# A change to a kernel

A Trainium2 kernel in raw Bass. Each change is traced through the code before it is run; then its result is given, and at the end why.

## The inputs

From the reference program:

~~~python
kernel_name = 'mk_decoder_postln_d1_seqx_r8_d62d4e'
~~~

The reference program's inputs, by name, type and shape:

~~~text
x: float32 [64, 128, 128]
ctx_768: float32 [64, 77, 96]
L0_attn_attention_mask: float32 [4, 128]
L0_attn_rel_embeddings: float32 [64, 128]
L0_attn_Wq: float32 [128, 128]
L0_attn_bq: float32 [128]
L0_attn_Wk: float32 [128, 128]
L0_attn_bk: float32 [128]
L0_attn_Wv: float32 [128, 128]
L0_attn_bv: float32 [128]
L0_attn_Wo: float32 [128, 128]
L0_attn_bo: float32 [128]
L0_attn_ln_scale: float32 [128]
L0_attn_ln_bias: float32 [128]
L0_xattn_W_d2v: float32 [128, 96]
L0_xattn_b_d2v: float32 [128]
L0_xattn_W_img: float32 [128, 128]
L0_xattn_b_img: float32 [128]
L0_xattn_W_txt: float32 [128, 128]
L0_xattn_b_txt: float32 [128]
L0_xattn_W_att0: float32 [64, 128]
L0_xattn_b_att0: float32 [64]
L0_xattn_W_att1: float32 [64, 128]
L0_xattn_b_att1: float32 [64]
L0_xattn_W_f1: float32 [512, 256]
L0_xattn_b_f1: float32 [512]
L0_xattn_W_f2: float32 [128, 512]
L0_xattn_b_f2: float32 [128]
L0_ffn_Wg: float32 [4, 128, 4]
L0_ffn_bg: float32 [4, 4]
L0_ffn_W1: float32 [4, 128, 512]
L0_ffn_b1: float32 [4, 512]
L0_ffn_W2: float32 [4, 512, 128]
L0_ffn_b2: float32 [4, 128]
~~~

## The kernel

This version passes the check below. Parts that the changes do not touch are left out, as marked.

~~~python
import math
from contextlib import ExitStack
import numpy as np
import concourse.bass as bass
from concourse import mybir
F32 = mybir.dt.float32
F16 = mybir.dt.float16
BF16 = mybir.dt.bfloat16
ALU = mybir.AluOpType
ACT = mybir.ActivationFunctionType
AX_X = mybir.AxisListType.X
AX_XY = mybir.AxisListType.XY
RMAX = bass.bass_isa.ReduceOp.max
P = 128
B, S, H = 64, 128, 128
NB = 4
NBLK = B // NB
TOK = NB * S
# ... lines 19 to 23 left out
HG = 4
UNITS = NB * NH // HG
# ... lines 26 to 46 left out
class Count:
    def __init__(self, sem, per, credit=0):
        self.sem, self.per, self.credit = sem, per, credit
    def at(self, i, n):
        return i * self.per + (n + self.credit)
# ... lines 52 to 62 left out
    out, at = [], 0
# ... lines 64 to 68 left out
        at = end
    return out
def hold(eng, spare, sem, value):
    eng.wait_ge(sem, value)
    eng.sem_inc(spare, 1)
# ... lines 74 to 82 left out
def attention_stage(nc, held, dr, X):
    with ExitStack() as ctx:
        def sb(name, shape, dt=F32):
            return ctx.enter_context(nc.sbuf_tensor("a_" + name, shape, dt))
        def bank(name, dt=F32):
            return ctx.enter_context(nc.psum_tensor("a_" + name, [P, 512], dt))
        def sem(name):
            return held.enter_context(nc.semaphore("a_" + name))
        Wq, Wk, Wv, Wo = (sb(n, [P, H]) for n in ("Wq", "Wk", "Wv", "Wo"))
        bq, bk = sb("bq", [P, 1]), sb("bk", [P, 1])
# ... lines 93 to 95 left out
        half = sb("half", [P, NB])
# ... lines 97 to 102 left out
        QH, QL, KH, KL = (sb(n, [P, TOK], F16) for n in ("QH", "QL", "KH", "KL"))
# ... lines 104 to 108 left out
        POS = sb("POS", [P, 2, ROWX, S])
        VN = sb("VN", [P, NB, NH, DH])
        V = sb("V", [P, NB, NH, DH + 1])
        T = sb("T", [P, 3, HG, S])
# ... lines 113 to 118 left out
        XO, XL, R = (sb(n, [P, NB, H]) for n in ("XO", "XL", "R"))
        st = sb("st", [P, NB, 6])
        mv = sb("mv", [P, NB, 2])
        rstd = sb("rstd", [P, NB])
        flat = POS[:, :, :, :].rearrange("p f x r -> p (f x r)")
# ... lines 124 to 156 left out
        t_ok = Count(sem("t_ok"), UNITS, credit=2)
# ... lines 158 to 166 left out
        x_ok = Count(sem("x_ok"), 2)
        r_ok = Count(sem("r_ok"), 1, credit=1)
        link_s = Count(sem("link"), 7, credit=1)
        var_ok = Count(sem("var_ok"), 2)
        rstd_ok = Count(sem("rstd_ok"), 2)
        spare_pool, spare_dve, spare_sp = sem("spare_pool"), sem("spare_dve"), sem("spare_sp")
        block = ctx.enter_context(nc.Block())
        c2p_col, p2c_col = position_buckets()
        loads = [(dr["rel"], rel), (dr["Wk"], Wk[:, :]), (dr["bk"].rearrange("(p a) -> p a", a=1), bk[:, :])]
# ... lines 176 to 437 left out
        def _(act):
# ... lines 439 to 464 left out
            def exponentials(i, u):
                act.wait_ge(t_ok.sem, t_ok.at(i, u + 1))
                act.wait_ge(et_ps.sem, et_ps.at(i, u - 2))
                for h in range(HG):
                    last = act.activation(E[:, u % 3, h, :], T[:, u % 3, h, :], ACT.Exp, bias=nm[:, u % 3, h:h + 1],
                                          scale=-1.0)
# ... lines 471 to 513 left out
        def _(dve):
# ... lines 515 to 715 left out
                            evacuate(i, 1, c)
                    if u == UNITS + TAIL - 1:
                        output_sum(i)
            body(0, first=True)
            with dve.Fori(1, NBLK - 1) as i:
                body(i)
# ... lines 722 to 727 stand in the diff
MAGIC = 12582912.0
FFN = 512
# ... lines 730 to 736 stand in the diff
            return ctx.enter_context(nc.sbuf_tensor("b_" + name, shape, dt))
        def bank(name, dt=F32):
            return ctx.enter_context(nc.psum_tensor("b_" + name, [P, 2048 // mybir.dt.size(dt)], dt))
        def sem(name):
            used.append(ctx.enter_context(nc.semaphore("b_" + name)))
            return used[-1]
        VIS = sb("VIS", [P, B, CTX])
        IMG = sb("IMG", [P, B, CTX])
        KT = [VIS, sb("KT1", [P, B, CTX])]
        shape = {"d2v": (P, 1, DIN), "img": (P, 1, H), "txt": (P, 1, H), "att0": (H // 2, 1, H),
                 "att1": (H // 2, 1, H), "f1": (P, OC, 2 * H), "f2": (P, 1, FFN)}
        def views(tile, dt):
            flat, at, out = tile[:, :, :].rearrange("p b c -> p (b c)"), 0, {}
            if dt != F32:
                flat = flat.bitcast(dt)
            for n in QUANT:
                m, c, k = shape[n]
                out[n] = flat[0:m, at:at + c * k].rearrange("p (c k) -> p c k", c=c)
# ... lines 755 to 757 left out
        QT = {"d2v": sb("QTd2v", [P, 1, P], BF16), "img": sb("QTimg", [P, 1, P], BF16),
              "txt": sb("QTtxt", [P, 1, P], BF16), "att0": sb("QTatt0", [P, 1, P], BF16),
              "att1": sb("QTatt1", [P, 1, P], BF16), "f1": sb("QTf1", [P, 2, FFN], BF16),
              "f2": sb("QTf2", [P, OC, P], BF16)}
        col = {n: sb("c" + n, [P, 1]) for n in ("d2v", "img", "txt", "att0", "att1")}
        bf1 = sb("bf1", [P, OC])
        att_all = sb("att_all", [P, 2, H // 2])
        bf2_all = sb("bf2_all", [P, H])
        wsum = sb("wsum", [P, 7])
        wscale, whalf, wneg = (sb(n, [P, 7]) for n in ("wscale", "whalf", "wneg"))
        ones = sb("ones", [P, P])
        identb = sb("identb", [P, P], BF16)
        ident = sb("ident", [P, P])
        QN = ("ctx", "vis", "img", "x", "cat", "h")
# ... lines 772 to 778 stand in the diff
        r32 = sb("r32", [P, 4, TOK])
        qb = sb("qb", [P, 4, TOK], BF16)
        qT = sb("qT", [P, 4, TOK], BF16)
        FU = sb("FU", [P, 4, NB, S])
        T = sb("T", [P, 4, NB, CTX])
        A = sb("A", [P, 4, NB, CTX])
        AT = sb("AT", [P, 4, NB, S])
# ... lines 786 to 788 left out
        QF = IMG[:, :, :].rearrange("p b d -> p (b d)").bitcast(BF16)[:, 0:B * S].rearrange("p (b s) -> p b s", b=B)
        HR = KT[0][:, :, :].rearrange("p b d -> p (b d)")[:, 0:2 * OC * TOK].rearrange("p (j c t) -> p j c t", j=2, c=OC)
        QH = KT[1][:, :, :].rearrange("p b d -> p (b d)").bitcast(BF16)[:, 0:2 * OC * TOK]\
            .rearrange("p (j c t) -> p j c t", j=2, c=OC)
        R = AT[:, 0:2, :, :]
        st = sb("st", [P, 2, NB, 6])
        mv = sb("mv", [P, 2, NB, 2])
        rstd = sb("rstd", [P, 2, NB])
        half = sb("half", [P, NB])
        weights, loaded, consts = sem("weights"), sem("loaded"), sem("consts")
        spare_pool, spare_dve, spare_act = sem("spare_pool"), sem("spare_dve"), sem("spare_act")
        bk = [bank(f"b{n}") for n in range(8)]
        loads = []
# ... lines 802 to 816 left out
        with nc.Block() as block:
# ... lines 818 to 821 left out
            def _(sp):
                with nc.allow_non_contiguous_dma(reason="bias columns, once"):
                    for k, (src, dst) in enumerate(loads):
                        sp.dma_start(dst, src).then_inc(weights if k < len(QUANT) else loaded, 16)
            @block.gpsimd
            def _(pool):
                identity(pool, ident[:, :], P, consts, 0)
                pool.memset(ones[:, :], 1.0).then_inc(consts, 1)
                pool.memset(half[:, :], -0.5).then_inc(consts, 1)
                pool.wait_ge(consts, 4)
                pool.tensor_copy(identb[:, :], ident[:, :]).then_inc(consts, 1)
# ... lines 833 to 865 left out
            def _(pe):
                pe.wait_ge(w_sum, 1)
                pe.wait_ge(consts, 5)
                pe.matmul(bk[0][:, 0:7], ones[:, :], wsum[:, :], start=True, stop=True).then_inc(w_tot, 1)
                pe.wait_ge(w_q, 7)
                for t, (name, c, k) in enumerate(tiles):
                    m, n = Wn[name].shape[0], min(P, Wn[name].shape[2] - k * P)
                    if t >= 8:
                        pe.wait_ge(w_cp, t - 7)
                    pe.transpose(bk[t % 8][0:n, 0:m // 2].bitcast(BF16), Wb[name][:, c, k * P:k * P + n],
                                 identb[0:m, 0:m]).then_inc(w_ps, 1)
            @block.scalar
            def _(act):
                for t, (name, c, k) in enumerate(tiles):
                    m, n = Wn[name].shape[0], min(P, Wn[name].shape[2] - k * P)
                    dst = QT[name][0:n, k, c * P:c * P + m]
                    act.wait_ge(w_ps, t + 1)
                    src = bk[t % 8][0:n, 0:m // 2].bitcast(BF16)
                    if m < P:
                        act.activation(QT[name][0:n, 0, m:2 * m], src, ACT.Copy)
                    act.activation(dst, src, ACT.Copy).then_inc(w_cp, 1)
        def amax(block, q, src, w=None, more=()):
            red, tot, chain = sem(f"red{q}"), sem(f"tot{q}"), sem(f"qchain{q}")
            @block.gpsimd
            def _(pool):
                pool.wait_ge(red, 1)
                pool.partition_all_reduce(gm[:, q:q + 1], am[:, q:q + 1], P, RMAX).then_inc(tot, 1)
# ... lines 893 to 911 left out
        def linear_pass(tag, q, src, src_rows, width, transposed, weight, dst):
            r_ok, q_ok, t_ps, t_ok, m_ps = (Count(sem(tag + n), 4) for n in ("r_ok", "q_ok", "t_ps", "t_ok", "m_ps"))
            m_ok = Count(sem(tag + "m_ok"), 4, credit=4)
            cols = NB * width
            with nc.Block() as block:
                @block.vector
                def _(dve):
                    with dve.Fori(0, NBLK // 4) as i:
                        for j in range(4):
                            hold(dve, spare_dve, m_ok.sem, m_ok.at(i, j - 3))
                            dve.tensor_scalar(r32[0:src_rows, j, 0:cols].rearrange("p (b d) -> p b d", b=NB),
                                              src[0:src_rows, bass.ds((i * 4 + j) * NB, NB), :],
                                              qi[0:src_rows, q:q + 1], MAGIC, ALU.mult, ALU.add).then_inc(r_ok.sem, 1)
                        for j in range(4):
                            dve.wait_ge(r_ok.sem, r_ok.at(i, j + 1))
                            dve.tensor_scalar(qb[0:src_rows, j, 0:cols], r32[0:src_rows, j, 0:cols], MAGIC, 127.0,
                                              ALU.subtract, ALU.min).then_inc(q_ok.sem, 1)
# ... lines 929 to 950 left out
                def _(act):
                    jw = QUANT.index(weight)
                    act.sem_inc(m_ok.sem, m_ok.credit)
                    with act.Fori(0, NBLK // 4) as i:
# ... lines 955 to 961 left out
                        for j in range(4):
                            act.wait_ge(m_ps.sem, m_ps.at(i, j + 1))
                            act.activation(dst[:, bass.ds((i * 4 + j) * NB, NB), :],
                                           bk[4 + j][:, 0:CB4].rearrange("p (b c) -> p b c", b=NB),
                                           ACT.Identity, bias=col[weight][:, :],
                                           scale=sc[:, jw:jw + 1]).then_inc(m_ok.sem, 1)
# ... lines 968 to 976 left out
            def _(dve):
                dve.reduce_sum(avg[:, :], IMG[:, :, :], AX_X).then_inc(avg_ok, 1)
                dve.wait_ge(avg_ok, 1)
                dve.tensor_scalar(avg[:, :], avg[:, :], 1.0 / CTX, None, ALU.mult).then_inc(avg_ok, 1)
                dve.wait_ge(avg_ok, 2)
            amax(block, 2, IMG[:, :, :], w=(3, 4))
        r_ok, q_ok, m_ps = (Count(sem("k_" + n), 4) for n in ("r_ok", "q_ok", "m_ps"))
# ... lines 984 to 1006 left out
            def _(pe):
                with pe.Fori(0, NBLK // 4) as i:
                    for j in range(4):
                        pe.wait_ge(q_ok.sem, q_ok.at(i, j + 1))
                        pe.wait_ge(m_ok.sem, m_ok.at(i, j - 1))
                        at = 3 * (j % 2)
                        for l in range(2):
                            pe.matmul(bk[at + l][:, 0:CB4], QT[f"att{l}"][:, 0, :], qb[:, j, 0:CB4], start=True, stop=True)
                        for b in range(NB):
                            for l in range(2):
                                last = pe.matmul(bk[at + 2][0:CTX, b * H + l * H // 2:b * H + (l + 1) * H // 2],
                                                 qb[:, j, b * CTX:(b + 1) * CTX], QT[f"att{l}"][:, 0, 0:H // 2],
                                                 start=True, stop=True)
                        last.then_inc(m_ps.sem, 1)
            @block.scalar
            def _(act):
                act.sem_inc(m_ok.sem, m_ok.credit)
                with act.Fori(0, NBLK // 4) as i:
                    for j in range(4):
                        at = 3 * (j % 2)
                        act.wait_ge(kv_ok.sem, kv_ok.at(i, j - 3))
                        act.wait_ge(m_ps.sem, m_ps.at(i, j + 1))
                        for l in range(2):
                            act.activation(KB[0:CTX, j, l, :, :],
                                           bk[at + 2][0:CTX, :].rearrange("p (b l d) -> p b l d", b=NB, l=2)[:, :, l, :],
                                           ACT.Identity, scale=sc[0:CTX, 3 + l:4 + l])
                        for l in range(2):
                            last = act.activation(KT[l][:, bass.ds((i * 4 + j) * NB, NB), :],
                                                  bk[at + l][:, 0:CB4].rearrange("p (b c) -> p b c", b=NB),
                                                  ACT.Identity, bias=col[f"att{l}"][:, :], scale=sc[:, 3 + l:4 + l])
                        last.then_inc(m_ok.sem, 1)
# ... lines 1038 to 1041 left out
        r_ok, q_ok, t_ps, t_ok, f_ps, f_ok = (Count(sem("t_" + n), 4) for n in
# ... lines 1043 to 1046 left out
        with nc.Block() as block:
            @block.gpsimd
            def _(pool):
                with pool.Fori(0, NBLK // 4) as i:
                    for l in range(2):
                        for j in range(4):
                            if l == 0:
                                hold(pool, spare_pool, q_ok.sem, q_ok.at(i, j + 1))
                            else:
                                hold(pool, spare_pool, v_ps.sem, v_ps.at(i, j + 1))
                            for d in range(2):
                                last = pool.tensor_copy(KK[0:CTX, j, :, d * H // 2:(d + 1) * H // 2],
                                                        KV[l][0:CTX, bass.ds((i * 4 + j) * NB, NB), :])
                            last.then_inc(kk.sem, 1)
            @block.vector
            def _(dve):
                with dve.Fori(0, NBLK // 4) as i:
# ... lines 1064 to 1071 left out
                    for l in range(2):
# ... lines 1073 to 1091 left out
                        for j in range(4):
# ... lines 1093 to 1098 left out
                            dve.scalar_tensor_tensor(dst, bk[j][:, :], 0.1, src,
                                                     ALU.mult, ALU.add).then_inc(u_ok.sem, 1)
            @block.tensor
            def _(pe):
                with pe.Fori(0, NBLK // 4) as i:
                    for j in range(4):
                        pe.wait_ge(q_ok.sem, q_ok.at(i, j + 1))
# ... lines 1106 to 1108 left out
                        last.then_inc(t_ps.sem, 1)
                    for j in range(4):
                        pe.wait_ge(t_ok.sem, t_ok.at(i, j + 1))
# ... lines 1112 to 1139 left out
            def _(act):
                with act.Fori(0, NBLK // 4) as i:
                    for j in range(4):
                        act.wait_ge(t_ps.sem, t_ps.at(i, j + 1))
                        act.activation(qT[:, j, :], bk[j][:, 0:TOK // 2].bitcast(BF16), ACT.Copy).then_inc(t_ok.sem, 1)
                    for j in range(4):
                        act.wait_ge(f_ps.sem, f_ps.at(i, j + 1))
                        act.activation(FU[:, j, :, :].rearrange("p b s -> p (b s)"), bk[4 + j][:, :], ACT.Identity,
                                       bias=col["txt"][:, :], scale=sc[:, 2:3]).then_inc(f_ok.sem, 1)
                    for l in range(2):
                        for j in range(4):
                            n = 4 * l + j + 1
                            act.wait_ge(su_ok.sem, su_ok.at(i, n))
                            act.activation(A[:, j, :, :], T[:, j, :, :], ACT.Exp, scale=EMB_SCALE).then_inc(e_ok.sem, 1)
                        for j in range(4):
                            n = 4 * l + j + 1
# ... lines 1156 to 1162 stand in the diff
        hm_ok = Count(sem("h_max"), 1)
        def hidden(pe, blk, oc, dst):
            pe.matmul(dst, QT["f1"][:, 0, oc * P:(oc + 1) * P], QF[:, bass.ds(blk * NB, NB), :], start=True, stop=False)
            return pe.matmul(dst, QT["f1"][:, 1, oc * P:(oc + 1) * P],
# ... lines 1167 to 1172 stand in the diff
                dve.tensor_scalar(flat, flat, qi[:, 4:5], MAGIC, ALU.mult, ALU.add).then_inc(quant, 1)
                dve.tensor_scalar(qavg32[:, :], avg[:, :], qi[:, 4:5], MAGIC, ALU.mult, ALU.add).then_inc(quant, 1)
                dve.memset(HM[:, :], -3.0e38).then_inc(quant, 1)
                dve.wait_ge(quant, 3)
                dve.tensor_scalar(QF[:, :, :].rearrange("p b s -> p (b s)"), flat, MAGIC, 127.0,
                                  ALU.subtract, ALU.min).then_inc(quant, 1)
                dve.tensor_scalar(qavg[:, :], qavg32[:, :], MAGIC, 127.0, ALU.subtract, ALU.min).then_inc(quant, 1)
                dve.sem_inc(hr_ok.sem, hr_ok.credit)
                with dve.Fori(0, NBLK // 2) as i:
                    for n in range(2 * OC):
                        dve.wait_ge(h_ps.sem, h_ps.at(i, n + 1))
                        dve.reduce_max(hm[:, n:n + 1], bk[n][:, :], AX_X).then_inc(hr_ok.sem, 1)
                    dve.wait_ge(hr_ok.sem, hr_ok.at(i, 2 * OC))
                    dve.tensor_tensor(HM[:, :], HM[:, :], hm[:, :], ALU.max).then_inc(hm_ok.sem, 1)
                    hold(dve, spare_dve, hm_ok.sem, hm_ok.at(i, 1))
            @block.tensor
            def _(pe):
                pe.wait_ge(quant, 5)
                with pe.Fori(0, NBLK // 2) as i:
                    for n in range(2 * OC):
                        hold(pe, spare_act, hr_ok.sem, hr_ok.at(i, n + 1 - 2 * OC))
                        hidden(pe, i * 2 + n // OC, n % OC, bk[n][:, :]).then_inc(h_ps.sem, 1)
        with nc.Block() as block:
            hv = sem("hv")
            @block.scalar
            def _(act):
                for n in range(2 * OC):
                    act.activation(hm[:, n:n + 1], HM[:, n:n + 1], ACT.Relu, bias=bf1[:, n % OC:n % OC + 1],
                                   scale=sc[:, 5:6]).then_inc(hv, 1)
            @block.vector
# ... lines 1203 to 1220 stand in the diff
                    for n in range(2 * OC):
                        hold(pe, spare_act, hr_ok.sem, hr_ok.at(i, 2 * OC * nxt + n + 1 - OC))
                        blk = ((i + 1) & (NBLK // 2 - 1)) * 2 + n // OC if nxt else n // OC
                        hidden(pe, blk, n % OC, bk[n % OC][:, :]).then_inc(h_ps.sem, 1)
                pe.sem_inc(t_ps.sem, t_ps.credit)
                hidden_chunks(0, 0)
                with pe.Fori(0, NBLK // 2) as i:
                    for j in range(2):
                        pe.wait_ge(q_ok.sem, q_ok.at(i, (j + 1) * OC))
                        for t in range(NB):
                            for oc in range(OC):
                                last = pe.matmul(bk[4 + j][:, t * H:(t + 1) * H], QH[:, j, oc, t * S:(t + 1) * S],
                                                 QT["f2"][:, oc, :], start=oc == 0, stop=oc == OC - 1)
                        last.then_inc(y_ps.sem, 1)
                    hidden_chunks(i, 1)
                    for j in range(2):
                        pe.wait_ge(t_ok.sem, t_ok.at(i, j - 1))
                        pe.wait_ge(n_ok.sem, n_ok.at(i, j + 1))
                        for t in range(NB):
                            last = pe.transpose(bk[6 + j][:, t * S:(t + 1) * S], R[:, j, t, :], ident[:, :])
                        last.then_inc(t_ps.sem, 1)
            @block.scalar
            def _(act):
                def relus(i, nxt):
# ... lines 1245 to 1288 stand in the diff
                        hold(dve, spare_dve, st_ok.sem, st_ok.at(i, n))
                        for t in range(NB):
                            last = dve.bn_aggr(mv[:, j, t, :], st[:, j, t, :])
                        last.then_inc(mv_ok.sem, 1)
                        dve.wait_ge(mv_ok.sem, mv_ok.at(i, n))
# ... lines 1294 to 1313 stand in the diff
        def bank(name, dt=F32):
# ... lines 1315 to 1323 stand in the diff
        bg_all = sb("bg_all", [P, ROUNDS, EXPERTS])
        b2 = sb("b2", [P, EXPERTS])
        ident = sb("ident", [P, P])
        below = sb("below", [P, NB, EXPERTS, EXPERTS])
        euler = sb("euler", [P, NB * EXPERTS])
        Ch, Cl = (sb(n, [P, 2, TOK], F16) for n in ("Ch", "Cl"))
# ... lines 1330 to 1336 left out
        CWB = sb("CWB", [P, 2, EXPERTS, TOK])
        HF = sb("HF", [P, 4, TOK])
        Hh, Hl = (sb(n, [P, 2, OC, TOK], F16) for n in ("Hh", "Hl"))
        ACC = sb("ACC", [P, 2, TOK])
        PR = sb("PR", [P, 2, TOK])
        bH = [bank(f"H{n}") for n in range(4)]
        bY = [bank(f"Y{n}") for n in range(2)]
# ... lines 1344 to 1352 stand in the diff
        LOADS = 16 * len(loads)
        with nc.Block() as block:
            @block.sync
            def _(sp):
                with nc.allow_non_contiguous_dma(reason="small weights and biases, once"):
                    for src, dst in loads:
                        sp.dma_start(dst, src).then_inc(loaded, 16)
            @block.gpsimd
            def _(pool):
                identity(pool, ident[:, :], P, consts, 0)
                pool.memset(below[:, :, :, :], 1.0).then_inc(consts, 1)
                pool.memset(euler[:, :], math.e).then_inc(consts, 1)
                pool.wait_ge(consts, 4)
                pool.affine_select(out=below[:, :, :, :], in_=below[:, :, :, :], compare_op=ALU.is_ge, fill=0.0,
                                   base=-1, pattern=[[0, NB], [1, EXPERTS], [-1, EXPERTS]],
                                   channel_multiplier=0).then_inc(consts, 1)
            @block.vector
# ... lines 1370 to 1376 stand in the diff
                        f, h, l = ((t[tuple([slice(None)] * dims)] for t in (full, hi, lo)))
                        f, h, l = (t.rearrange(flat[dims]) for t in (f, h, l))
                        if stage == 0:
                            ins = dve.tensor_scalar(f, f, WSCALE, None, ALU.mult)
                        elif stage == 1:
                            ins = dve.tensor_copy(h, f)
                        else:
                            ins = dve.tensor_tensor(l, f, h, ALU.subtract)
                        ins.then_inc(chain, 1)
                        n += 1
                    if stage == 0:
                        dve.tensor_scalar(b2[:, :], b2[:, :], WSCALE, None, ALU.mult).then_inc(chain, 1)
                        n += 1
                    dve.wait_ge(chain, n)
        def pairs(name, credit=0):
            return Count(sem(name), 2, credit)
        def groups(name, credit=0):
            return Count(sem(name), GROUPS, credit)
        def chunks(name, credit=0):
# ... lines 1396 to 1398 left out
        rows_in, b_in = Count(sem("rows_in"), 32), Count(sem("b_in"), 2 * 16 * EXPERTS)
        y_ps, p_ok, y_ok = groups("y_ps", credit=1), groups("p_ok", credit=2), groups("y_ok", credit=GROUPS)
        h_ps, hf_ok, hh_ok, hl_ok = (chunks(n, c) for n, c in (("h_ps", 0), ("hf_ok", 0), ("hh_ok", 4), ("hl_ok", 4)))
        route = Count(sem("route"), 2 * 10)
        PASSES = ROUNDS * PAIRED
# ... lines 1404 to 1411 left out
        def up(pe, n, g, f):
# ... lines 1413 to 1417 left out
            pe.matmul(dst, W1l[:, e, cols], Ch[:, j, :], start=False, stop=True).then_inc(h_ps.sem, 1)
        def down(pe, n, g, f):
# ... lines 1420 to 1427 left out
            if f == OC - 1:
                last.then_inc(y_ps.sem, 1)
# ... lines 1430 to 1443 left out
        with nc.Block() as block:
# ... lines 1445 to 1461 left out
            def high_half(act, n, m):
                if not isinstance(n, int):
                    act.wait_ge(h_ps.sem, h_ps.at(n, max(OC, 16 * (m - 1))))
                    act.wait_ge(y_ok.sem, y_ok.at(n, 1 - GROUPS))
                act.activation(Ch[:, m % 2, :], CUR[:, tokens(n, m)], ACT.Copy).then_inc(ch_ok.sem, 1)
            def hidden(act, n, g, f):
                k = g * OC + f
                act.wait_ge(h_ps.sem, h_ps.at(n, k + 1))
                act.wait_ge(hl_ok.sem, hl_ok.at(n, k - 3))
                act.activation(HF[:, k % 4, :], bH[k % 4][:, :], ACT.Gelu_apprx_tanh,
                               bias=b1[:, g % EXPERTS, f:f + 1], scale=1.0 / WSCALE).then_inc(hf_ok.sem, 1)
                if g >= 1 and f == 0:
                    act.wait_ge(y_ps.sem, y_ps.at(n, g - 1))
                act.activation(Hh[:, g % 2, f, :], bH[k % 4][:, :], ACT.Gelu_apprx_tanh,
                               bias=b1[:, g % EXPERTS, f:f + 1], scale=1.0 / WSCALE).then_inc(hh_ok.sem, 1)
# ... lines 1477 to 1483 left out
            def _(act):
                act.sem_inc(hh_ok.sem, hh_ok.credit)
                high_half(act, 0, 0)
                for f in range(OC):
                    hidden(act, 0, 0, f)
                gate_rows_copy(act, 0, 0)
                with act.Fori(0, PASSES) as n:
                    for g in range(1, GROUPS + 1):
                        m, stage = 1 + (g - 1) // EXPERTS, (g - 1) % EXPERTS
                        for f in range(OC):
                            if (stage, f) == (0, 0):
                                high_half(act, n, m)
                            if (stage, f) == (2, 2):
                                gate_rows_copy(act, n, m)
                            hidden(act, n, g, f)
            @block.sync
            def _(sp):
                def spread(n, m):
                    hold(sp, spare_sp, ct_ok.sem, ct_ok.at(n, m + 1))
                    if not isinstance(n, int):
                        hold(sp, spare_sp, b_in.sem, b_in.at(n, 16 * EXPERTS * m))
                        hold(sp, spare_sp, p_ok.sem, p_ok.at(n, EXPERTS * (m - 1)))
                    sp.dma_start(rows[m % 2].rearrange("t e p -> (t e) p"), CWR[:, m % 2, :])\
                        .then_inc(rows_in.sem, 16)
                    hold(sp, spare_sp, rows_in.sem, rows_in.at(n, 16 * (m + 1)))
                    for e in range(EXPERTS):
                        sp.dma_start(CWB[:, m % 2, e, :].rearrange("p (t s) -> p t s", t=NB),
                                     rows[m % 2:m % 2 + 1, :, e, :].to_broadcast([P, NB, P])).then_inc(b_in.sem, 16)
                spread(0, 0)
                with sp.Fori(0, PASSES) as n:
                    for m in (1, 2):
                        spread(n, m)
            @block.gpsimd
            def _(pool):
                def exponentials(n, m):
                    pool.wait_ge(d_ok.sem, d_ok.at(n, m + 1))
                    pool.tensor_tensor(EX[:, :, :].rearrange("p t e -> p (t e)"), euler[:, :],
                                       D[:, :, :].rearrange("p t e -> p (t e)"), ALU.pow).then_inc(ex_ok.sem, 1)
                exponentials(0, 0)
                with pool.Fori(0, PASSES) as n:
                    for m in (1, 2):
                        exponentials(n, m)
            @block.vector
            def _(dve):
                dve.sem_inc(hl_ok.sem, hl_ok.credit)
                dve.sem_inc(p_ok.sem, p_ok.credit)
                dve.sem_inc(y_ok.sem, y_ok.credit)
                def col(t):
                    return t.rearrange("p (t a) -> p t a", a=1).to_broadcast([P, NB, EXPERTS])
                def routing(n, m, part):
# ... lines 1534 to 1541 left out
                    if part == 0:
# ... lines 1543 to 1547 left out
                        dve.tensor_tensor(D[:, :, :], LG[:, :, :], col(mxl[:, :]), ALU.subtract).then_inc(d_ok.sem, 1)
# ... lines 1549 to 1559 left out
                    if part == 3:
                        link(dve.reciprocal(ril[:, :], sml[:, :]))
                        dve.wait_ge(ct_ps.sem, ct_ps.at(n, m))
                        dve.tensor_tensor(CWN[:, :, :], CW[:, :, :], col(ril[:, :]), ALU.mult).then_inc(cw_ok.sem, 1)
# ... lines 1564 to 1567 left out
                def hidden_low(n, g, f):
                    k = g * OC + f
                    dve.wait_ge(hh_ok.sem, hh_ok.at(n, k + 1))
                    if g >= 1 and f == 0:
                        dve.wait_ge(y_ps.sem, y_ps.at(n, g - 1))
# ... lines 1573 to 1600 left out
def output_stage(nc, held, X, CUR, out):
    with ExitStack() as ctx:
        def sb(name, shape, dt=F32):
            return ctx.enter_context(nc.sbuf_tensor("d_" + name, shape, dt))
        def sem(name):
            return held.enter_context(nc.semaphore("d_" + name))
        ident = sb("ident", [P, P])
        half = sb("half", [P, NB])
        CB = sb("CB", [P, 2, TOK])
        R = sb("R", [P, 2, NB, H])
        O = sb("O", [P, 2, NB, H])
        st = sb("st", [P, 2, NB, 6])
        mv = sb("mv", [P, 2, NB, 2])
        rstd = sb("rstd", [P, 2, NB])
        bT = [ctx.enter_context(nc.psum_tensor(f"d_T{n}", [P, 512], F32)) for n in range(2)]
        consts, spare_dve, spare_act = sem("consts"), sem("spare_dve"), sem("spare_act")
        cb_ok, t_ps, x_ok, st_ok, mv_ok, var_ok, rstd_ok, n_ok = (
# ... lines 1618 to 1621 left out
        with nc.Block() as block:
            @block.gpsimd
            def _(pool):
                identity(pool, ident[:, :], P, consts, 0)
                pool.memset(half[:, :], -0.5).then_inc(consts, 1)
                pool.wait_ge(consts, 3)
                with pool.Fori(0, PAIRED) as i:
                    for j in range(2):
                        pool.wait_ge(var_ok.sem, var_ok.at(i, j + 1))
                        pool.tensor_tensor(rstd[:, j, :], rstd[:, j, :], half[:, :], ALU.pow).then_inc(rstd_ok.sem, 1)
            @block.scalar
            def _(act):
                with act.Fori(0, PAIRED) as i:
                    for j in range(2):
                        act.wait_ge(t_ps.sem, t_ps.at(i, j - 1))
                        act.activation(CB[:, j, :], CUR[:, bass.ds((i * 2 + j) * TOK, TOK)], ACT.Copy)\
                            .then_inc(cb_ok.sem, 1)
            @block.tensor
            def _(pe):
                pe.wait_ge(consts, 3)
                pe.sem_inc(t_ps.sem, t_ps.credit)
                with pe.Fori(0, PAIRED) as i:
                    for j in range(2):
                        pe.wait_ge(cb_ok.sem, cb_ok.at(i, j + 1))
                        hold(pe, spare_act, x_ok.sem, x_ok.at(i, j - 1))
                        for t in range(NB):
                            last = pe.transpose(bT[j][:, t * S:(t + 1) * S], CB[:, j, t * S:(t + 1) * S], ident[:, :])
                        last.then_inc(t_ps.sem, 1)
            @block.vector
            def _(dve):
                dve.sem_inc(x_ok.sem, x_ok.credit)
                dve.sem_inc(n_ok.sem, n_ok.credit)
                with dve.Fori(0, PAIRED) as i:
                    for j in range(2):
                        n = j + 1
                        dve.wait_ge(t_ps.sem, t_ps.at(i, n))
                        dve.wait_ge(n_ok.sem, n_ok.at(i, j - 1))
                        dve.tensor_tensor(R[:, j, :, :], bT[j][:, :].rearrange("p (b h) -> p b h", b=NB),
                                          X[:, bass.ds((i * 2 + j) * NB, NB), :], ALU.add).then_inc(x_ok.sem, 1)
                        dve.wait_ge(x_ok.sem, x_ok.at(i, n))
                        for t in range(NB):
                            last = dve.bn_stats(st[:, j, t, :], R[:, j, t, :])
                        last.then_inc(st_ok.sem, 1)
                        hold(dve, spare_dve, st_ok.sem, st_ok.at(i, n))
                        for t in range(NB):
                            last = dve.bn_aggr(mv[:, j, t, :], st[:, j, t, :])
                        last.then_inc(mv_ok.sem, 1)
                        dve.wait_ge(mv_ok.sem, mv_ok.at(i, n))
                        dve.tensor_scalar(rstd[:, j, :], mv[:, j, :, 1], 1e-5, None, ALU.add).then_inc(var_ok.sem, 1)
                    for j in range(2):
                        dve.wait_ge(rstd_ok.sem, rstd_ok.at(i, j + 1))
                        dve.wait_ge(stored[j].sem, stored[j].at(i, 0))
                        for t in range(NB):
                            last = dve.tensor_scalar(O[:, j, t, :], R[:, j, t, :], mv[:, j, t, 0:1],
                                                     rstd[:, j, t:t + 1], ALU.subtract, ALU.mult)
                        last.then_inc(n_ok.sem, 1)
            @block.sync
            def _(sp):
                for j in range(2):
                    sp.sem_inc(stored[j].sem, stored[j].credit)
                with sp.Fori(0, PAIRED) as i:
                    for j in range(2):
                        sp.wait_ge(n_ok.sem, n_ok.at(i, j + 1))
                        sp.dma_start(out_rows[:, bass.ds((i * 2 + j) * NB, NB), :], O[:, j, :, :])\
                            .then_inc(stored[j].sem, 16)
                for j in range(2):
                    sp.wait_ge(stored[j].sem, 16 * (PAIRED + 1))
def build(nc, a, out):
    dr = dict(a)
    for group in ("L0_attn_", "L0_xattn_", "L0_ffn_"):
        dr.update({k[len(group):]: v for k, v in a.items() if k.startswith(group)})
    dr["rel"] = dr["rel_embeddings"]
    with ExitStack() as ctx:
# ... lines 1695 to 1702 stand in the diff
    import concourse.bacc as _bacc
    from concourse import mybir as _mybir
    from concourse.bass_utils import run_bass_kernel_spmd as _run
    nc = _bacc.Bacc("TRN2", target_bir_lowering=False, num_devices=1)
    arrays, aps = {}, {}
    for name, value in inputs.items():
# ... lines 1709 to 1712 left out
    out = nc.dram_tensor("out", (B, S, H), _mybir.dt.float32, kind="ExternalOutput").ap()
# ... lines 1714 to 1716 left out
~~~

## The check

Each version is built for the chip and then run in the instruction-level simulator with its race detector on. The run must end, and the outputs must be finite and agree with the reference within bounds. A version can fail by a data race, a semaphore race, a deadlock, NaN or inf, wrong values, a read of memory that it has not written, or a refusal by the build. The simulator fills memory that was never written with NaN and refuses most reads of bytes that still belong to an earlier tile. The race detector takes semaphore waits and drains, with what follows from them, as order. Queue order serves between TensorE's matmuls and transposes, except in the row-tile case below; on another engine it does not order a compute instruction's write after an earlier compute instruction's read, whatever the distance. It also counts as data races, when nothing orders them, two engines on one PSUM bank and 32-partition quadrant, reads included; two matmuls from different row tiles of one tiling mode into one bank and quadrant; and two Pool instructions in which different Q7 cores both read or both write the same 16 partitions, the cores being counted from each operand's start partition. A wait on an engine's compute instruction covers its earlier compute instructions. Most reads of SBUF or PSUM bytes last written under another tensor's name are refused, padding included.

## Change 1, to the kernel above

~~~diff
--- before.py
+++ after.py
@@ -722,6 +722,16 @@
             body(NBLK - 1, last=True)
             for k in range(len(NORM_STEPS)):
                 norm_step(NBLK - 1, k)
+ROUNDS, EXPERTS = 4, 4
+WSCALE = 256.0
+def expert_weights(SH):
+    n = EXPERTS * FFN
+    flat = SH[:, :]
+    half = flat[:, 2 * n:4 * n].bitcast(F16)
+    full = [flat[:, 0:n], flat[:, n:2 * n]]
+    high = [half[:, 0:n], half[:, n:2 * n]]
+    low = [half[:, 2 * n:3 * n], half[:, 3 * n:4 * n]]
+    return full, high, low
 CTX, DIN = 77, 96
 CB4 = NB * CTX
 PITCH = 80
@@ -730,7 +740,7 @@
 OC = FFN // P
 EMB_SCALE = 1.0 / math.sqrt(H)
 QUANT = ("d2v", "img", "txt", "att0", "att1", "f1", "f2")
-def cross_attention_stage(nc, held, dr, X, CUR):
+def cross_attention_stage(nc, held, dr, X, CUR, SH):
     used = []
     with ExitStack() as ctx:
         def sb(name, shape, dt=F32):
@@ -772,7 +782,7 @@
         am, gm, qs, qi = (sb(n, [P, 6]) for n in ("am", "gm", "qs", "qi"))
         sc = sb("sc", [P, 7])
         C = CUR[:, 0:B * DIN].rearrange("p (b d) -> p b d", b=B)
-        KV = [sb(f"KV{l}", [P, B, H // 2]) for l in range(2)]
+        KV = [SH[:, l * B * H // 2:(l + 1) * B * H // 2].rearrange("p (b d) -> p b d", b=B) for l in range(2)]
         avg = sb("avg", [P, B])
         qavg = sb("qavg", [P, B], BF16)
         qavg32 = sb("qavg32", [P, B])
@@ -1156,7 +1166,15 @@
                             act.wait_ge(at_ps.sem, at_ps.at(i, n))
                             act.activation(AT[0:CTX, j, :, :].rearrange("p b s -> p (b s)"), bk[4 + j][0:CTX, :],
                                            ACT.Copy).then_inc(at_ok.sem, 1)
+        fetched, parts = sem("fetched"), sem("parts")
+        full, high, low = expert_weights(SH)
         with nc.Block() as block:
+            @block.sync
+            def _(sp):
+                sp.dma_start(full[0].rearrange("p (e f) -> p e f", e=EXPERTS), dr["W1"].rearrange("e h f -> h e f"))\
+                    .then_inc(fetched, 16)
+                sp.dma_start(full[1].rearrange("p (e c h) -> p e c h", e=EXPERTS, c=OC),
+                             dr["W2"].rearrange("e (c p) h -> p e c h", p=P)).then_inc(fetched, 16)
             amax(block, 4, FUALL[:, :].rearrange("p (b s) -> p b s", b=B), w=(5,), more=(avg[:, :],))
         quant = sem("quant")
         h_ps, hr_ok = Count(sem("h_ps"), 2 * OC), Count(sem("h_red"), 2 * OC, credit=2 * OC)
@@ -1167,6 +1185,18 @@
                              qavg[:, bass.ds(blk * NB, NB)].rearrange("p (b a) -> p b a", a=1)
                              .to_broadcast([P, NB, S]), start=False, stop=True)
         with nc.Block() as block:
+            @block.gpsimd
+            def _(pool):
+                pool.wait_ge(fetched, 32)
+                for w in full:
+                    pool.tensor_scalar(w, w, WSCALE, 1.0, ALU.mult, ALU.mult).then_inc(parts, 1)
+                pool.wait_ge(parts, 2)
+                for w, hi in zip(full, high):
+                    pool.tensor_copy(hi, w).then_inc(parts, 1)
+                pool.wait_ge(parts, 4)
+                for w, hi, lo in zip(full, high, low):
+                    pool.tensor_tensor(lo, w, hi, ALU.subtract).then_inc(parts, 1)
+                pool.wait_ge(parts, 6)
             @block.vector
             def _(dve):
                 flat = FUALL[:, :]
@@ -1203,18 +1233,30 @@
             def _(dve):
                 dve.wait_ge(hv, 2 * OC)
             amax(block, 5, hm[:, :].rearrange("p (a c) -> p a c", a=1), w=(6,))
-        h_ps, hr_ok, r_ok, q_ok = (Count(sem("y_" + n), 2 * OC, credit=c) for n, c in
-                                   (("h_ps", 0), ("hr_ok", OC), ("r_ok", 0), ("q_ok", 0)))
-        y_ps, s_ok, x_ok, st_ok, mv_ok, var_ok, rstd_ok, n_ok = (
-            Count(sem("y_" + n), 2) for n in ("y_ps", "s_ok", "x_ok", "st_ok", "mv_ok", "var_ok", "rstd_ok", "n_ok"))
-        t_ps, t_ok, xw_ok = (Count(sem("y_" + n), 2, credit=2) for n in ("t_ps", "t_ok", "xw_ok"))
+        h_ps, hr_ok, q_ok = (Count(sem("y_" + n), 2 * OC, credit=c) for n, c in
+                             (("h_ps", 0), ("hr_ok", OC), ("q_ok", 0)))
+        y_ps, st_ok, mv_ok, var_ok, rstd_ok, nb_ok, n_ok, xf_ok = (
+            Count(sem("y_" + n), 2) for n in ("y_ps", "st_ok", "mv_ok", "var_ok", "rstd_ok", "nb_ok", "n_ok", "xf_ok"))
+        t_ps, t_ok, xw_ok, s_ok = (Count(sem("y_" + n), 2, credit=2) for n in ("t_ps", "t_ok", "xw_ok", "s_ok"))
+        folded = sem("y_folded")
+        XF = T[:, :, :, :].rearrange("p j b c -> p (j b c)")[:, 0:2 * TOK].rearrange("p (j b h) -> p j b h", j=2, b=NB)
+        nb = sb("nb", [P, 2, NB])
+        hscale, hbias = sb("hscale", [P, 1]), sb("hbias", [P, OC])
         with nc.Block() as block:
             @block.gpsimd
             def _(pool):
                 with pool.Fori(0, NBLK // 2) as i:
                     for j in range(2):
+                        hold(pool, spare_pool, s_ok.sem, s_ok.at(i, j - 1))
+                        pool.tensor_tensor(XF[:, j, :, :], X[:, bass.ds((i * 2 + j) * NB, NB), :],
+                                           bf2_all[:, :].rearrange("p (a h) -> p a h", a=1).to_broadcast([P, NB, H]),
+                                           ALU.add).then_inc(xf_ok.sem, 1)
+                    for j in range(2):
                         pool.wait_ge(var_ok.sem, var_ok.at(i, j + 1))
                         pool.tensor_tensor(rstd[:, j, :], rstd[:, j, :], half[:, :], ALU.pow).then_inc(rstd_ok.sem, 1)
+                    for j in range(2):
+                        hold(pool, spare_pool, n_ok.sem, n_ok.at(i, j + 1))
+                        pool.tensor_copy(X[:, bass.ds((i * 2 + j) * NB, NB), :], R[:, j, :, :]).then_inc(xw_ok.sem, 1)
             @block.tensor
             def _(pe):
                 def hidden_chunks(i, nxt):
@@ -1245,44 +1287,45 @@
                     for n in range(2 * OC):
                         j, oc = n // OC, n % OC
                         act.wait_ge(h_ps.sem, h_ps.at(i, 2 * OC * nxt + n + 1))
-                        act.activation(HR[:, j, oc, :], bk[oc][:, :], ACT.Relu, bias=bf1[:, oc:oc + 1],
-                                       scale=sc[:, 5:6]).then_inc(hr_ok.sem, 1)
+                        act.activation(HR[:, j, oc, :], bk[oc][:, :], ACT.Relu, bias=hbias[:, oc:oc + 1],
+                                       scale=hscale[:, :]).then_inc(hr_ok.sem, 1)
                 act.sem_inc(t_ok.sem, t_ok.credit)
-                act.sem_inc(xw_ok.sem, xw_ok.credit)
                 act.sem_inc(hr_ok.sem, hr_ok.credit)
+                act.wait_ge(folded, 2)
                 relus(0, 0)
                 with act.Fori(0, NBLK // 2) as i:
                     relus(i, 1)
                     for j in range(2):
+                        act.wait_ge(nb_ok.sem, nb_ok.at(i, j + 1))
+                        for t in range(NB):
+                            last = act.activation(R[:, j, t, :], R[:, j, t, :], ACT.Identity,
+                                                  bias=nb[:, j, t:t + 1], scale=rstd[:, j, t:t + 1])
+                        last.then_inc(n_ok.sem, 1)
+                    for j in range(2):
                         act.wait_ge(t_ps.sem, t_ps.at(i, j + 1))
                         act.activation(CUR[:, bass.ds((i * 2 + j) * TOK, TOK)], bk[6 + j][:, :], ACT.Copy)\
                             .then_inc(t_ok.sem, 1)
-                        act.activation(X[:, bass.ds((i * 2 + j) * NB, NB), :], R[:, j, :, :], ACT.Copy)\
-                            .then_inc(xw_ok.sem, 1)
             @block.vector
             def _(dve):
+                dve.tensor_tensor(hscale[:, :], sc[:, 5:6], qi[:, 5:6], ALU.mult).then_inc(folded, 1)
+                dve.tensor_scalar(hbias[:, :], bf1[:, :], qi[:, 5:6], None, ALU.mult).then_inc(folded, 1)
+                dve.sem_inc(s_ok.sem, s_ok.credit)
+                dve.sem_inc(xw_ok.sem, xw_ok.credit)
                 with dve.Fori(0, NBLK // 2) as i:
                     for j in range(2):
                         for oc in range(OC):
-                            n = j * OC + oc + 1
-                            dve.wait_ge(hr_ok.sem, hr_ok.at(i, n))
-                            dve.tensor_scalar(HR[:, j, oc, :], HR[:, j, oc, :], qi[:, 5:6], MAGIC,
-                                              ALU.mult, ALU.add).then_inc(r_ok.sem, 1)
-                            dve.wait_ge(r_ok.sem, r_ok.at(i, n))
-                            dve.tensor_scalar(QH[:, j, oc, :], HR[:, j, oc, :], MAGIC, 127.0,
-                                              ALU.subtract, ALU.min).then_inc(q_ok.sem, 1)
+                            dve.wait_ge(hr_ok.sem, hr_ok.at(i, j * OC + oc + 1))
+                            dve.tensor_scalar(QH[:, j, oc, :], HR[:, j, oc, :], MAGIC, MAGIC,
+                                              ALU.add, ALU.subtract).then_inc(q_ok.sem, 1)
                     for j in range(2):
-                        r = R[:, j, :, :]
                         n = j + 1
                         hold(dve, spare_dve, t_ps.sem, t_ps.at(i, j - 1))
                         hold(dve, spare_dve, xw_ok.sem, xw_ok.at(i, j - 1))
+                        hold(dve, spare_dve, xf_ok.sem, xf_ok.at(i, n))
                         dve.wait_ge(y_ps.sem, y_ps.at(i, n))
-                        dve.scalar_tensor_tensor(r, bk[4 + j][:, :].rearrange("p (b h) -> p b h", b=NB), sc[:, 6:7],
-                                                 bf2_all[:, :].rearrange("p (a h) -> p a h", a=1).to_broadcast([P, NB, H]),
-                                                 ALU.mult, ALU.add).then_inc(s_ok.sem, 1)
-                        dve.wait_ge(s_ok.sem, s_ok.at(i, n))
-                        dve.tensor_tensor(r, r, X[:, bass.ds((i * 2 + j) * NB, NB), :], ALU.add).then_inc(x_ok.sem, 1)
-                        dve.wait_ge(x_ok.sem, x_ok.at(i, n))
+                        dve.scalar_tensor_tensor(R[:, j, :, :], bk[4 + j][:, :].rearrange("p (b h) -> p b h", b=NB),
+                                                 sc[:, 6:7], XF[:, j, :, :], ALU.mult, ALU.add).then_inc(s_ok.sem, 1)
+                        hold(dve, spare_dve, s_ok.sem, s_ok.at(i, n))
                         for t in range(NB):
                             last = dve.bn_stats(st[:, j, t, :], R[:, j, t, :])
                         last.then_inc(st_ok.sem, 1)
@@ -1294,20 +1337,16 @@
                         dve.tensor_scalar(rstd[:, j, :], mv[:, j, :, 1], 1e-5, None, ALU.add).then_inc(var_ok.sem, 1)
                     for j in range(2):
                         dve.wait_ge(rstd_ok.sem, rstd_ok.at(i, j + 1))
-                        for t in range(NB):
-                            last = dve.tensor_scalar(R[:, j, t, :], R[:, j, t, :], mv[:, j, t, 0:1],
-                                                     rstd[:, j, t:t + 1], ALU.subtract, ALU.mult)
-                        last.then_inc(n_ok.sem, 1)
+                        dve.scalar_tensor_tensor(nb[:, j, :], mv[:, j, :, 0], -1.0, rstd[:, j, :],
+                                                 ALU.mult, ALU.mult).then_inc(nb_ok.sem, 1)
         with nc.Block() as block:
             @block.sync
             def _(sp):
                 for s in used:
                     sp.sem_clear(s)
-ROUNDS, EXPERTS = 4, 4
-WSCALE = 256.0
 GROUPS = 2 * EXPERTS
 PAIRED = NBLK // 2
-def experts_stage(nc, held, dr, CUR):
+def experts_stage(nc, held, dr, CUR, SH):
     with ExitStack() as ctx:
         def sb(name, shape, dt=F32):
             return ctx.enter_context(nc.sbuf_tensor("c_" + name, shape, dt))
@@ -1315,9 +1354,9 @@
             return ctx.enter_context(nc.psum_tensor("c_" + name, [P, 2048 // mybir.dt.size(dt)], dt))
         def sem(name):
             return held.enter_context(nc.semaphore("c_" + name))
-        W1, W2 = sb("W1", [P, EXPERTS, FFN]), sb("W2", [P, EXPERTS, OC, H])
-        W1h, W1l = (sb(n, [P, EXPERTS, FFN], F16) for n in ("W1h", "W1l"))
-        W2h, W2l = (sb(n, [P, EXPERTS, OC, H], F16) for n in ("W2h", "W2l"))
+        full, high, low = expert_weights(SH)
+        W1h, W1l = (w[0].rearrange("p (e f) -> p e f", e=EXPERTS) for w in (high, low))
+        W2h, W2l = (w[1].rearrange("p (e c h) -> p e c h", e=EXPERTS, c=OC) for w in (high, low))
         Wg = sb("Wg", [P, ROUNDS, EXPERTS])
         Wgh, Wgl = (sb(n, [P, ROUNDS, EXPERTS], F16) for n in ("Wgh", "Wgl"))
         b1 = sb("b1", [P, EXPERTS, OC])
@@ -1344,9 +1383,7 @@
         bG = bank("G")
         loaded, consts, chain = sem("loaded"), sem("consts"), sem("chain")
         spare_dve, spare_act, spare_sp = sem("spare_dve"), sem("spare_act"), sem("spare_sp")
-        loads = [(dr["W1"].rearrange("e h f -> h e f"), W1[:, :, :]),
-                 (dr["W2"].rearrange("e (c p) h -> p e c h", p=P), W2[:, :, :, :]),
-                 (dr["Wg"].rearrange("r h e -> h r e"), Wg[:, :, :]),
+        loads = [(dr["Wg"].rearrange("r h e -> h r e"), Wg[:, :, :]),
                  (dr["b1"].rearrange("e (c p) -> p e c", p=P), b1[:, :, :]),
                  (dr["bg"].rearrange("(a r) e -> a r e", a=1).to_broadcast([P, ROUNDS, EXPERTS]), bg_all[:, :, :]),
                  (dr["b2"].rearrange("e h -> h e"), b2[:, :])]
@@ -1370,7 +1407,7 @@
             def _(dve):
                 dve.wait_ge(loaded, LOADS)
                 flat = {4: "p a b c -> p (a b c)", 3: "p a b -> p (a b)"}
-                parts = [(W1, W1h, W1l, 3), (W2, W2h, W2l, 4), (Wg, Wgh, Wgl, 3)]
+                parts = [(Wg, Wgh, Wgl, 3)]
                 n = 0
                 for stage in range(3):
                     for full, hi, lo, dims in parts:
@@ -1695,8 +1732,9 @@
         X = ctx.enter_context(nc.sbuf_tensor("X", [P, B, H], F32))
         attention_stage(nc, ctx, dr, X)
         CUR = ctx.enter_context(nc.sbuf_tensor("CUR", [P, B * S], F32))
-        cross_attention_stage(nc, ctx, dr, X, CUR)
-        experts_stage(nc, ctx, dr, CUR)
+        SH = ctx.enter_context(nc.sbuf_tensor("SH", [P, 2 * B * H // 2], F32))
+        cross_attention_stage(nc, ctx, dr, X, CUR, SH)
+        experts_stage(nc, ctx, dr, CUR, SH)
         output_stage(nc, ctx, X, CUR, out)
 def kernel(**inputs):
     import numpy as _np
~~~

### Trace

1. Hunks in order.
 - `expert_weights(SH)` cuts SH into two fp32 quarters and four F16 pieces; `ROUNDS`, `EXPERTS` and `WSCALE` move up.
 - `KV[l]` becomes a view of SH.
 - The amax-4 block gains two SP DMAs on `fetched`.
 - The HM block gains a Pool conversion on `parts`.
 - The last block is rewritten. `hscale`/`hbias` (`folded`) fold the scale, and the `r_ok` and `x_ok` stages go. XF (a view of T, `xf_ok`) is made by Pool. `nb` is made by DVE (`nb_ok`), ACT normalises R (`n_ok`), and Pool writes X (`xw_ok`).
 - The experts stage loses W1, W2 and their halves, two loads and two split entries.
 - `build` allocates SH.

2. SH geometry. SH has 2·64·128//2 = 8192 fp32 columns. n = 4·512 = 2048. `full` covers 0:2048 and 2048:4096. `flat[:, 4096:8192].bitcast(F16)` has 8192 halves, cut at 2048, 4096, 6144 and 8192. The pieces are disjoint and end exactly at the edge. KV[0] is columns 0:4096 and KV[1] is 4096:8192, each 64·64. Everything carries the name SH, so no cross-name read arises.

3. Does the DMA overwrite KV while it is still read? The printed KV reader is Pool's `KK` copy, in the preceding Block; the DMAs sit in the next one. The passing code already depends on the Block boundary ordering engine work. The same boundary covers the KK copies. FUALL's definition is left out; it has B·S = 8192 columns. KV was formerly two separate 4096-column tensors, so FUALL could not span them and cannot be SH now.

4. Are the weights landed and converted in order? `pool.wait_ge(fetched, 32)` takes the full total of both DMAs, so the Trainium skill's DMA warning about partial counts on a shared semaphore does not bite. The innermost runs, f and h, are contiguous on both sides. Pool scales in place (`parts` 1, 2), waits 2, copies to F16 (3, 4), waits 4, subtracts (5, 6), waits 6. All operands are SBUF at partition 0 with 128 rows, so each core stays on its own 16 partitions. Concurrent DVE work touches FUALL, QF and HM, not SH.

5. Folded ReLU. qi[:,5] comes from the previous block's amax. `hscale = sc5*qi5` and `hbias = bf1*qi5`; ReLU commutes with a positive factor. ACT waits `folded` 2, the whole total, before `relus(0, 0)`. QH = (HR + MAGIC) − MAGIC in fp32 stages, as the Trainium skill gives VectorE's compute as FP32, so the rounding survives. The dropped `min 127`: the largest value is about 127 and rounds to 127. Last-bit differences may flip a rare rounding step, which is small.

6. Can ACT overwrite HR while DVE reads it, with `r_ok` gone? `relus(i, 1)` waits `h_ps`, incremented by `hidden_chunks(i, 1)`, which PE issues after `q_ok.at(i, 4)` and `q_ok.at(i, 8)`. Those follow all eight HR reads. QH's rewrite in trip i+1 waits `hr_ok`, hence `h_ps`, hence PE work after the y matmuls, and MATMULs complete in order. Both close.

7. XF and s_ok. XF uses 1024 of T's 4·4·77 = 1232 columns; Pool writes it whole before DVE reads, and T's exponentials ended blocks ago. Pool holds `s_ok.at(i, j-1)` = 2i+j+1. Trip 0 needs 1 and 2, which the credit 2 gives. In trip 1, j=0, it needs 3, the value left by STT (0,0). In trip 7, j=1, it needs 16 = 2 + 14, STT (6,1). DVE holds `xf_ok` 2i+j+1 before its STT: 1, 2, …, 16. Then `hold(... s_ok.at(i, n))` is 2i+j+3, exactly this STT, before bn_stats.

8. Pool reads X in the XF add and writes X later on the same queue, which is not order by itself. The copy holds `n_ok.at(i, j+1)`, from ACT after `nb_ok`, from DVE after the STT that held `xf_ok` for that add. The read is ordered before the write.

9. R across trips. The STT at (i, j) waits `t_ps` 2i+j+1 and `xw_ok` 2i+j+1, both with credit 2: the transpose and the copy of (i−1, j). ACT's in-place update waits `nb_ok`, after bn_stats and bn_aggr. PE and Pool both wait `n_ok` and only read R. This closes.

10. `xw_ok` has two incrementers: DVE's `sem_inc` of 2 and Pool's copies. Can a wait be met by the wrong ones? DVE is also the waiter, and its credit precedes its waits. Values 1 and 2 come from the credit; Pool's first increment needs `n_ok`, which follows DVE's trip-0 work. Value 3 in trip 1 therefore needs Pool. Pool's last two increments go unwaited, as ACT's last two `t_ok` increments do in this very block, before the clearing Block.

11. Small state. `nb`: DVE rewrites it in trip i+1 after `xw_ok`, behind `n_ok`, behind ACT's reads. `rstd` likewise, with Pool's pow joined by `rstd_ok`. `mv`: its rewrite follows `nb_ok` through the same chain. The nb formula is −mean·rstd, and ACT's Identity gives R·rstd − mean·rstd, as intended.

12. Banks. bk[4+j] is read by DVE's STT; PE rewrites it after `q_ok` of the next trip, issued after that STT. bk[6+j] is gated by `t_ok`. bk[0..3] keep `hr_ok`. No Pool operand is PSUM.

13. Deadlock? In trip i Pool does XF, pow, copy. DVE does quant, STT with statistics, nb. ACT does relus(i,1), normalise, CUR copies. PE does y, hidden, transposes. Relus need only hidden chunks, which need `q_ok` and earlier relus. XF of i+1 needs the STTs of i, which precede. No cycle, and trip 7 wraps its block as before.

14. Experts and space. W1h, W1l, W2h, W2l are SH views with the same index shapes; `parts` keeps Wg, so `n` counts 2, 3, 4. Stage B swaps 2·16 KiB of KV for 32 KiB of SH, plus about 52 bytes of `nb`, `hscale` and `hbias`; the total is not formable. The output stage gains 32 KiB over small buffers. `fetched`, `parts` and `folded` are in `used`, fully incremented before the clear.

15. Forecast. The riskiest access is Pool's late write of X and its unwaited last increments; `n_ok` closes the first and the Block boundary, on which ACT already relies, the second. Residual doubt lies in left-out allocations and the rounding change. A pass is expected.

Verdict before the run: it passes the check (chance of passing: 77 in 100).

### Result

The version failed with a data race.

~~~text
RaceCondition: Single-core race (core 0)
WRITE(d_st) without proper synchronization with prior op WRITE(c_CWB) that updates c_b_in to 4144, but this WRITE only waited on c_b_in >= 4096. The prior op is SDMA packets on HWDGE queue of SP (qSPDynamicHW) engines 0,1,2,3,4,5,6,7,8,9,10,11,12,13,14,15 (#746 on engine 0).
Prior Instruction I-7743 :  SP DMACopy out=[dt.float32@c_CWB_set+1024:[[4096, 128], [128, 4], [1, 128]]] in=[dt.float32@c_rows_set+256:[[0, 128], [512, 4], [1, 128]]] queue=qSPDynamicHW mode=Copy oob_is_err=True cce_op=AluOpType.bypass single_packet=False ant_dge_precooked=True  update:S[c_b_in]+=16
Current Instruction I-8318 : DVE BNStats wait:S[d_x_ok]>=R[DVE_tmp_8302] out=[dt.float32@d_st_set:[[48, 128], [1, 6]]] in=[dt.float32@d_R_set:[[1024, 128], [1, 128]]] 
~~~

## Trying a fix

`c_b_in` counts 128 a pass, and `spread(0, 0)` adds 64, so after `PASSES` = 32 it ends at 4160. The last `spread(n, 2)`, for which no later pass exists, raises it from 4096; 4144 is its third DMA, e = 2, matching offset 1024 in `c_CWB`. SP's last hold on `b_in` is `b_in.at(31, 128)` = 4096. The Block ends with four DMAs possibly in flight, and its boundary does not wait for these SP DMAs. `W1`, `W2` and their halves, 32 KiB at the front of the stage, formerly took the output stage's addresses. The line `full, high, low = expert_weights(SH)` replaces them, so `d_st`, 12.5 KiB in, now likely lies over `CWB`. The full count must be awaited before the Block ends; SP, the issuer, can do that. `rows_in` and `stored` already are.

~~~diff
--- before.py
+++ after.py
@@ -1551,4 +1551,5 @@
                     for m in (1, 2):
                         spread(n, m)
+                sp.wait_ge(b_in.sem, b_in.at(PASSES, 16 * EXPERTS))
             @block.gpsimd
             def _(pool):
~~~

`b_in.at(PASSES, 16 * EXPERTS)` is 32·128 + 64 = 4160, exactly the sum of 260 DMAs of 16, so the wait ends and leaves none of them in flight. SP then meets the Block boundary, which orders `d_st` and every other output tensor after the `CWB` writes. No allocation or other count changes. The remaining risk is a fault hidden behind this one, either a further overlap in the shifted layout or a value outside the bounds. Chance of passing: 88 in 100.

The patched version passed the check.

The run confirms that awaiting 4160 on SP closes the race; no chip ran the patched version. It cures the fault and gives up only the overlap of the last four copies with the end of the Block. The first try's "`W1`, `W2` and their halves, 32 KiB at the front of the stage, formerly took the output stage's addresses" names too much: the output buffers, about 13 KiB, fit within `W1` and `W2`, 16 KiB. No other printed place is seen to need the same wait; the waits for the `weights` and `loaded` DMAs of the cross-attention stage stand in left-out lines.

## Why change 1 failed

The deciding rule, from the Trainium skill's DMA page, is that only the full semaphore count means the data has landed. The unwaited copies also stand in the kernel before the change, where likely only layout protected them: the output buffers fell on W1 and W2, which were allocated first and had no late writer. SH now lies below both stages, so CWB roughly stays while the `d_` buffers rise by 32 KiB. A chip could let a late copy overwrite the statistics; how often depends on timing (not run).

The trace in hindsight. Step 14 went wrong. It dealt with the allocation change as capacity only: "The output stage gains 32 KiB over small buffers". It did not ask which old `c_` bytes those buffers now cover, or whether anything still writes them. Step 15's "the Block boundary, on which ACT already relies" rests on engine instructions, and step 3 argued the same way; neither tested the boundary for an SP DMA still in flight.

The printed code gave a warning, though any `b_in` waits by the readers of `CWB` are left out: the largest value that `hold(sp, spare_sp, b_in.sem, b_in.at(n, 16 * EXPERTS * m))` asks for is 64 short of the semaphore's final total. The exact new offset of CWB needs left-out sizes, but the loss of the cover does not.

The counts in steps 7 and 14 (1 to 16 for `s_ok`, 52 bytes, `n` at 2, 3, 4) recount correctly.

To carry over. When a change moves buffers between stages that reuse SBUF, compare each DMA semaphore's final total with the largest value waited on, look-ahead transfers of the last trip included, and see which later buffers now cover their destination.
